# A change to a kernel

A Trainium2 kernel in raw Bass. Each change is traced through the code before it is run; then its result is given, and at the end why.

## The inputs

From the reference program:

~~~python
kernel_name = 'mk_metaformer_d1_conv_nchw128_r2_5d9802'
~~~

The reference program's inputs, by name, type and shape:

~~~text
x: float32 [4, 64, 32, 32]
L0_conv_wq: float32 [64, 64]
L0_conv_wk: float32 [64, 64]
L0_conv_wv: float32 [64, 64]
L0_conv_rel_x: float32 [4, 7]
L0_conv_rel_y: float32 [4, 7]
L0_ffn_ffn_w1: float32 [33, 19, 64, 256]
L0_ffn_ffn_b1: float32 [33, 19, 256]
L0_ffn_ffn_w2: float32 [33, 19, 256, 64]
L0_ffn_ffn_b2: float32 [33, 19, 64]
L0_ffn_wq: float32 [33, 19, 64, 64]
L0_ffn_wk: float32 [33, 19, 64, 64]
L0_ffn_wv: float32 [33, 19, 64, 64]
L0_ffn_wo: float32 [33, 19, 64, 64]
L0_ffn_attn_mask: bool [33, 19]
L0_ffn_ffn_mask: bool [33, 19]
~~~

## The kernel

This version passes the check below. Parts that the changes do not touch are left out, as marked.

~~~python
from contextlib import ExitStack
from functools import partial
import concourse.bass as bass
from concourse import mybir
F32 = mybir.dt.float32
F32R = mybir.dt.float32r
I32 = mybir.dt.int32
U32 = mybir.dt.uint32
U8 = mybir.dt.uint8
ALU = mybir.AluOpType
ACT = mybir.ActivationFunctionType
X = mybir.AxisListType.X
P = 128
C = 64
HH, WW = 32, 32
NPOS = HH * WW
COLS = 2 * NPOS
KS, PAD = 7, 3
HP, WP = HH + 2 * PAD, WW + 2 * PAD
BR, BC = 8, 16
KR, KC = BR + KS - 1, BC + KS - 1
NKEY = KR * KC
NCH, CH = 3, 103
NPAIR = 16
XROW, YROW = 64, 96
TX, TY = 32 + KC - 1, 32 + KR - 1
NBLK = NPOS // (BR * BC)
NB, NOPS, HID = 33, 19, 256
NTILE = 16
NT = 2 * NTILE
NKC = NPOS // P
SCALE = float(C) ** -0.5
LN_C_EPS, LN_T_EPS = 1e-6, 1e-5
GBANK = (2, 6, 6, 6)
QBANK, VBANK, BBANK = (0, 7, 7, 7), (6, 7, 7, 7), (2, 3, 7, 7)
W2COLS = 2 * C + 2 + 1
TWICE = ((0, 0), (1, 0), (0, 1), (1, 1))
RING = 15
CENTRE_AT = ((0, 1, 2, 3), (7, 7, 7, 7))
VAR_AT = (((4, 0), (6, 0), (4, 0), (6, 0)), ((7, 0), (7, 0), (7, 0), (5, 0)))
SPREAD_AT = ((((4, 5), 0), ((6, 7), 0), ((4, 5), 0), ((6, 7), 0)),
             (((0, 1), 0), ((2, 3), 0), ((4, 5), 0), ((5, 7), 0)))
def build(nc, x, w_qk, w_q, w_v, bias_tables, key_onehot, masks, ident, mean_mat, spread_mat, iotas,
          attn_mask, ffn_mask, attn_pack, ffn_w1, ffn_pack, out):
    with ExitStack() as ctx:
        def sb(name, shape, dt=F32):
            return ctx.enter_context(nc.sbuf_tensor(name, shape, dt))
        def sem(name):
            return ctx.enter_context(nc.semaphore(name))
        ps = ctx.enter_context(nc.psum_tensor("ps", [P, 8, 512], F32))
# ... lines 51 to 57 left out
        onehot = sb("onehot", [P, KR, WP])
# ... lines 59 to 71 left out
        sq = sb("sq", [P, COLS])
        h2 = sb("h2", [P, COLS])
        arena = sb("arena", [P, 2 * 2 * NKC * 512])
        n_v = 2 * HP * WP
        q_map = arena[:, 0:COLS].rearrange("p (a x r c) -> p a x r c", a=2, x=2, c=BC)
        q_blk = arena[:, 0:COLS].rearrange("p (a n q) -> p a n q", a=2, q=BR * BC)
        b_map = arena[:, COLS:2 * COLS].rearrange("p (a n r c) -> p a n r c", a=2, r=BR, c=BC)
        b_blk = arena[:, COLS:2 * COLS].rearrange("p (a n q) -> p a n q", a=2, q=BR * BC)
        v_pad = arena[:, 2 * COLS:2 * COLS + n_v].rearrange("p (a h w) -> p a h w", a=2, w=WP)
        prt = arena.rearrange("p (a b c q) -> p a b c q", a=2, b=2, c=NKC)
        v_st = sb("v_st", [P, 2, NCH * CH])
        v_key = sb("v_key", [P, 2, NCH, P])
        prob = sb("prob", [P, 2, 2, NCH * CH])
        prob_t = sb("prob_t", [P, 2, 2, NCH, P])
        negmax = sb("negmax", [P, 2, 2])
# ... lines 87 to 94 left out
        top8 = sb("top8", [1, 8])
        idx8 = sb("idx8", [1, 8], U32)
        wa = sb("wa", [C, 4, C])
        twice_w = sb("twice_w", [P, P])
        qk_bd = sb("qk_bd", [P, P])
        vo_bd = sb("vo_bd", [P, P])
        h_st = sb("h_st", [P, 2, 2, 2, NPOS], F32R)
        g_st = sb("g_st", [P, 2, 2, NPOS], F32R)
        h_f, g_f = h_st.bitcast(F32), g_st.bitcast(F32)
        late = sb("late", [P, 2 * COLS])
        vk = late[:, 0:COLS].rearrange("p (b c d) -> p b c d", b=2, d=P)
        pr = late[:, COLS:2 * COLS].rearrange("p (n k) -> p n k", n=2)
        h_pad = late[:, 0:n_v].rearrange("p (a h w) -> p a h w", a=2, w=WP)
        h_in = h_pad[:, :, PAD:PAD + HH, PAD:PAD + WW]
        w1d = sb("w1d", [P, HID])
        w2p = sb("w2p", [P, W2COLS])
        hid = [arena[:, t * COLS:t * COLS + COLS].rearrange("p (a b) -> p a b", a=4) for t in range(2)]
        next_steps = nc.dram_tensor("next_steps", (NOPS, NB + 1), I32, kind="Internal").ap()
        names = """x0_loaded x1_loaded eye_loaded w_loaded c_loaded m_loaded t_loaded mean_loaded s_loaded zeroed w_zeroed eps_set
            idle_set centre_ready centred centre_copied squared var_ready std_ready normed wk_turned wk_copied tab_ready tab_copied masks_set pads_set k_loaded q_ready q_copied
            v_ready v_copied bias_ready bias_added v_staged scores_ready
            negmax_ready exp_done rinv_ready probs_ready probs_turned pt_copied v_turned
            vk_copied pv_done mixed spread_ready row_turned dve_step op_max decided passed
            info_read ffn_done table_ready table_spilled table_loaded
            inv_ready normed_summed var_copied var_turned rooted aw_loaded fw_loaded fold_ready fold_a fold_d g_ready g_high g_low
            vo_ready vo_copied s_ready s_negmax s_exp s_rinv s_prob s_turned s_pt s_pv
            h_ready twice_set twice_ready twice_high twice_low key_high key_twin key_low key_low_twin
            hid_ready relu_act relu_dve hid_down summed stored""".split()
        S = {n: sem(n) for n in names}
# ... lines 124 to 128 left out
        def routing(eng):
            name = eng.engine.name
            op, entry, step, cur, last, stride, am, fm, alone, other, n_att, n_ffn, event = (
                eng.alloc_register(f"{name}_{k}")
                for k in "op entry step cur last stride am fm alone other n_att n_ffn event".split())
            for reg in (n_att, n_ffn, event, cur):
                eng.reg_mov(reg, 0)
            def sections():
                return eng.snap(n_att, min_val=0, max_val=NB) + eng.snap(n_ffn, min_val=0, max_val=NB)
            def load_next(inside=0):
                eng.wait_ge(S["table_loaded"], 16)
                eng.wait_ge(S["decided"], sections() + inside + 1)
                eng.sem_inc(S["passed"], 1)
                eng.load(op, idx8[0:1, 0:1])
                at = (eng.snap(op, min_val=0, max_val=NOPS - 1) * (NB + 1)
                      + eng.snap(cur, min_val=0, max_val=NB))
                eng.load(entry, table[0:1, bass.ds(at, 1)])
                eng.sem_inc(S["info_read"], 1)
                eng.reg_alu(step, entry, 2, op=ALU.arith_shift_right)
                eng.reg_alu(am, entry, 1, op=ALU.bitwise_and)
                eng.reg_alu(fm, entry, 2, op=ALU.bitwise_and)
                eng.reg_add(cur, step, 1)
                eng.reg_alu(cur, cur, NB, op=ALU.min)
            def do_section(work, done):
                work(eng.snap(n_att, min_val=0, max_val=NB),
                     eng.snap(n_ffn, min_val=0, max_val=NB),
                     eng.snap(event, min_val=0, max_val=NB),
                     eng.snap(eng.snap(step, min_val=0, max_val=NB - 1) * NOPS
                              + eng.snap(op, min_val=0, max_val=NOPS - 1)))
                eng.reg_add(done, done, 1)
            def run_event(attention, feed_forward):
                def section(mask, work, done):
                    with eng.If(eng.snap(mask, min_val=0, max_val=2) > 0):
                        do_section(work, done)
                section(am, attention, n_att)
                section(fm, feed_forward, n_ffn)
                eng.reg_add(event, event, 1)
                load_next()
            def run(attention, feed_forward, finish_norm=None, first=None, loads_itself=False):
                eng.reg_alu(alone, am, 1, op=ALU.logical_shift_left)
                eng.reg_alu(alone, fm, alone, op=ALU.bitwise_and)
                eng.reg_alu(alone, fm, alone, op=ALU.subtract)
                if finish_norm:
                    eng.reg_alu(other, alone, 2, op=ALU.bitwise_xor)
                    with eng.If(eng.snap(other, min_val=0, max_val=2) > 0):
                        finish_norm()
                with eng.If(eng.snap(alone, min_val=0, max_val=2) > 0):
                    do_section(first or feed_forward, n_ffn)
                    eng.reg_add(event, event, 1)
                    if not loads_itself:
                        load_next()
                eng.reg_mov(last, step)
                with eng.Fori(step, NB, stride):
                    run_event(attention, feed_forward)
                    eng.reg_alu(stride, step, last, op=ALU.subtract)
                    eng.reg_mov(last, step)
            return load_next, run, sections
# ... lines 186 to 209 left out
            def attention(a, f, ev, row):
                sp.wait_ge(S["fold_d"], a + 1)
                sp.dma_start(wa[:], attn_pack[bass.ds(row, 1)].rearrange("o c k d -> (o c) k d")
                             ).then_inc(S["aw_loaded"], 16)
            def feed_forward(a, f, ev, row):
                sp.wait_ge(S["ffn_done"], f + 1)
                for h in range(2):
                    sp.dma_start(w1d[C * h:C * h + C, :],
                                 ffn_w1[bass.ds(row, 1)].rearrange("o c k -> (o c) k")
                                 ).then_inc(S["fw_loaded"], 16)
                sp.dma_start(w2p[:], ffn_pack[bass.ds(row, 1)].rearrange("o p k -> (o p) k")
                             ).then_inc(S["fw_loaded"], 16)
# ... lines 222 to 257 left out
            def add_up(j):
                s = slice(j * 512, j * 512 + 512)
                pool.wait_ge(S["h_ready"], j + 1)
                nc.gpsimd.tensor_tensor(osum[:, s], x2f[:, s], h2[:, s], ALU.add
                                        ).then_inc(S["normed_summed"], 1)
# ... lines 263 to 267 left out
        def _(pe):
            def centre(j, bank=None):
                nc.tensor.matmul(ps[:, j if bank is None else bank, :], centre_w[:], x2f[:, j * 512:j * 512 + 512],
                                 start=True, stop=True).then_inc(S["centred"], 1)
            def variance(k, j):
                bank, at = VAR_AT[k][j]
                pe.wait_ge(S["squared"], 4 * k + j + 1)
                if k == 0 and j >= 2:
                    pe.wait_ge(S["normed"], j - 1)
                for s in range(4):
                    mm = nc.tensor.matmul(ps[32 * s:32 * s + 32, bank, at:at + P], mean_w[:, P:P + 32],
                                          sq[:, j * 512 + P * s:j * 512 + P * s + P], start=True, stop=True)
                mm.then_inc(S["var_ready"], 1)
            def spread(k, j):
                banks, at = SPREAD_AT[k][j]
                if k == 1 and j < 3:
                    pe.wait_ge(S["rooted"], 1)
                else:
                    pe.wait_ge(S["inv_ready"], 5 if k else j + 1)
                for odd in range(2):
                    for r in range(2):
                        mm = nc.tensor.matmul(ps[:, banks[r], at + P * odd:at + P * odd + P],
                                              spread_w[C * r:C * r + C, odd, :],
                                              sq[C * r:C * r + C, j * 512:j * 512 + P], start=True, stop=True)
                mm.then_inc(S["spread_ready"], 1)
            def keep_busy(bank, n):
                for i in range(n):
                    nc.tensor.matmul(ps[:, bank, 0:256], idle_in[:, 0:P], idle_in[:, 0:256],
                                     start=True, stop=True)
# ... lines 297 to 299 left out
            def tables():
                pe.wait_ge(S["t_loaded"], 48)
                pe.wait_ge(S["eye_loaded"], 16)
                nc.tensor.transpose(ps[0:C, 5, 0:C], wqk[:, C:P], eye[0:C, 0:C]).then_inc(S["wk_turned"], 1)
                for h in range(2):
                    nc.tensor.matmul(ps[C * h:C * h + C, 7, 0:TX + TY], wq_nat[:], rel_tab[:],
                                     start=True, stop=True)
            def fold_keys():
                pe.wait_ge(S["wk_copied"], 1)
                for h in range(2):
                    mm = nc.tensor.matmul(ps[C * h:C * h + C, 7, P:P + C], wq_nat[:], wk_nat[:],
                                          start=True, stop=True)
                mm.then_inc(S["tab_ready"], 1)
            def queries(j):
                pe.wait_ge(S["normed"], j + 1)
                r0 = 16 * (j % 2)
                nc.tensor.matmul(ps[:, QBANK[j], :], wqk_bd[:], h_in[:, j // 2, r0:r0 + 16, :],
                                 start=True, stop=True).then_inc(S["q_ready"], 1)
            def values(j):
                pe.wait_ge(S["normed"], 3)
                r0 = 16 * (j % 2)
                nc.tensor.matmul(ps[:, VBANK[j], :], wv_bd[:], h_in[:, j // 2, r0:r0 + 16, :],
                                 start=True, stop=True).then_inc(S["v_ready"], 1)
            def biases(a, half):
                pe.wait_ge(S["normed"], 2 + 2 * a)
                bank = BBANK[2 * a + half]
                by_row = ps[:, bank, :].rearrange("p (x n r c) -> p x n r c", x=2, n=4, r=BR)
# ... lines 327 to 339 left out
                mm.then_inc(S["bias_ready"], 1)
            pe.wait_ge(S["centre_ready"], 1)
            pe.wait_ge(S["x0_loaded"], 32)
            centre(0)
# ... lines 344 to 351 left out
            spread(0, 0)
            pe.wait_ge(S["tab_copied"], 4)
            spread(0, 1)
            centre(3)
            variance(0, 2)
            pe.wait_ge(S["centre_copied"], 1)
            queries(0)
            pe.wait_ge(S["centre_copied"], 3)
            biases(0, 0)
            variance(0, 3)
            spread(0, 2)
            pe.wait_ge(S["centre_copied"], 4)
            biases(0, 1)
            spread(0, 3)
            def turn_row(bank, src=h2):
                nc.tensor.transpose(ps[0:1, bank, 0:P], src[:, 0:1], eye[:]).then_inc(S["row_turned"], 1)
            def scores(p):
                a, hb, xb = p // 8, p % 8 // 2, p % 2
                blk = 4 * xb + hb
                if p >= 2:
                    pe.wait_ge(S["exp_done"], p - 1)
                for h in range(2):
                    nc.tensor.matmul(ps[:, 2 * xb + h, 0:NKEY], q_blk[C * h:C * h + C, a, blk, :],
                                     h_pad[C * h:C * h + C, a, BR * hb:BR * hb + KR, BC * xb:BC * xb + KC],
                                     start=True, stop=False)
                for h in range(2):
                    mm = nc.tensor.matmul(ps[:, 2 * xb + h, 0:NKEY], b_blk[C * h:C * h + C, a, blk, :],
                                          onehot[C * h:C * h + C, :, 0:KC], start=False, stop=True)
                mm.then_inc(S["scores_ready"], 1)
            def turn_values(p):
                pp = p % 2
                pe.wait_ge(S["v_staged"], p + 1)
                if p > 0:
                    pe.wait_ge(S["vk_copied"], p)
                for c in range(NCH):
                    mm = nc.tensor.transpose(ps[0:CH, 6, c * P:c * P + P],
                                             v_st[:, pp, c * CH:c * CH + CH], eye[:])
                mm.then_inc(S["v_turned"], 1)
            def turn_probs(p):
                pp = p % 2
                pe.wait_ge(S["probs_ready"], p + 1)
                if p > 0:
                    pe.wait_ge(S["pt_copied"], p)
                for h in range(2):
                    for c in range(NCH):
                        mm = nc.tensor.transpose(ps[0:CH, 4 + h, c * P:c * P + P],
                                                 prob[:, pp, h, c * CH:c * CH + CH], eye[:])
                mm.then_inc(S["probs_turned"], 1)
            def mix(p):
                pp = p % 2
                pe.wait_ge(S["pt_copied"], p + 1)
                pe.wait_ge(S["vk_copied"], p + 1)
                if p > 0:
                    pe.wait_ge(S["mixed"], p)
                for c in range(NCH):
                    for h in range(2):
                        mm = nc.tensor.matmul(ps[C * h:C * h + C, 7, 0:P],
                                              v_key[0:CH, pp, c, C * h:C * h + C],
                                              prob_t[0:CH, pp, h, c, :],
                                              start=(c == 0), stop=(c == NCH - 1))
                mm.then_inc(S["pv_done"], 1)
            load_next, run, sections = routing(pe)
            pe.wait_ge(S["k_loaded"], 32)
            pe.wait_ge(S["q_copied"], 1)
            pe.wait_ge(S["bias_added"], 2)
            scores(0)
            scores(1)
            pe.wait_ge(S["w_loaded"], 32)
            pe.wait_ge(S["normed"], 4)
            values(0)
            queries(1)
            turn_probs(0)
            pe.wait_ge(S["v_copied"], 1)
            turn_values(0)
            pe.wait_ge(S["q_copied"], 2)
            scores(2)
            values(1)
# ... lines 429 to 431 left out
            for p in range(1, NPAIR - 2):
# ... lines 433 to 447 left out
                if p == 6:
                    pe.wait_ge(S["q_copied"], 3)
                if p == 10:
                    pe.wait_ge(S["q_copied"], 4)
                scores(p + 2)
                if p < 3:
                    pe.wait_ge(S["bias_added"], p + 2)
                if p in (3, 6):
                    pe.wait_ge(S["q_copied"], 3 + p // 6)
                if p in (4, 5):
                    pe.wait_ge(S["v_copied"], p - 1)
                if p == 7:
                    pe.wait_ge(S["decided"], 1)
                if p == 10:
                    load_next()
                if p in (8, 10, 12):
                    pe.wait_ge(S["centre_copied"], p // 2 + 1)
                if p in (9, 11, 13):
                    pe.wait_ge(S["var_copied"], (p - 7) // 2)
# ... lines 467 to 471 left out
            spread(1, 0)
            spread(1, 1)
            mix(15)
            spread(1, 2)
            pe.wait_ge(S["mixed"], NPAIR)
            centre(3, 7)
            pe.wait_ge(S["h_ready"], 3)
            variance(1, 3)
            def finish_norm():
                spread(1, 3)
            def attention(a, f, ev, row):
                base = pe.snap(NT * a)
                chunks = pe.snap(4 * pe.snap(a + f))
                pe.wait_ge(S["aw_loaded"], 16 * (a + 1))
                pe.wait_ge(S["h_ready"], chunks + 3)
                pe.sem_inc(S["passed"], 1)
                for h in range(2):
# ... lines 489 to 493 left out
                def twice(c, bank):
                    for h in range(2):
                        mm = nc.tensor.matmul(ps[:, bank + h, :], twice_w[C * h:C * h + C, :],
                                              h2[C * h:C * h + C, c * 512:c * 512 + 512],
                                              start=True, stop=True)
                    mm.then_inc(S["twice_ready"], 1)
                def queries(b2, c):
                    if b2 == 1:
                        pe.wait_ge(S["g_low"], 8 * a + 4 + 2 * c)
                    s0 = b2 * NPOS + c * 512
                    nc.tensor.matmul(ps[:, GBANK[2 * b2 + c], :], qk_bd[:], h2[:, s0:s0 + 512],
                                     start=True, stop=True).then_inc(S["g_ready"], 1)
                def values(b2, cs, bank):
                    for i, c in enumerate(cs):
                        s0 = b2 * NPOS + c * P
                        mm = nc.tensor.matmul(ps[:, bank + i // 4, (i % 4) * P:(i % 4) * P + P],
                                              h2[:, s0:s0 + P], vo_bd[:], start=True, stop=True)
                    mm.then_inc(S["vo_ready"], 1)
# ... lines 512 to 598 left out
            def feed_forward(a, f, ev, row, first=False):
                chunks = pe.snap(4 * pe.snap(a + f))
                pe.wait_ge(S["fw_loaded"], 48 * (f + 1))
                def up(t, c):
                    set0 = 4 * (t % 2)
                    pe.wait_ge(S["h_ready"], chunks + t + 1)
                    for h in range(2):
                        mm = nc.tensor.matmul(ps[:, set0 + 2 * h + c, :],
                                              w1d[C * h:C * h + C, c * P:c * P + P],
                                              h2[C * h:C * h + C, t * 512:t * 512 + 512],
                                              start=True, stop=True)
                    mm.then_inc(S["hid_ready"], 1)
                def down(t):
                    set0, bank = 4 * (t % 2), t // 2
                    for i in range(2):
                        c = i ^ bank
                        pe.wait_ge(S["relu_act"], 8 * f + 2 * t + i + 1)
                        pe.wait_ge(S["relu_dve"], 8 * f + 2 * t + i + 1)
                        for h in range(2):
                            mm = nc.tensor.matmul(ps[C * h:C * h + C, set0 + bank, :],
                                                  w2p[:, c * C:c * C + C], hid[t % 2][:, 2 * h + c, :],
                                                  start=(i == 0), stop=(i == 1))
                    mm.then_inc(S["hid_down"], 1)
                up(0, 0)
                up(0, 1)
                if first:
                    up(1, 0)
                    spread(1, 3)
                    down(0)
                pe.wait_ge(S["h_ready"], chunks + 4)
                if not first:
                    up(1, 0)
# ... lines 631 to 633 left out
                up(2, 1)
                pe.wait_ge(S["h_ready"], chunks + 5)
                up(2, 0)
                down(1)
                turn_row(6)
                up(3, 1)
                pe.wait_ge(S["h_ready"], chunks + 6)
                pe.wait_ge(S["decided"], a + f + 2)
                up(3, 0)
# ... lines 643 to 646 left out
        def _(act):
            def load_table(func):
                nc.scalar.activation(spare[:, 0:1], eps_c[:, 0:1], func)
            def square(k, j):
                bank = CENTRE_AT[k][j]
                act.wait_ge(S["centred"], 4 * k + j + 1)
                nc.scalar.activation(sq[:, j * 512:j * 512 + 512], ps[:, bank, :],
                                     ACT.Square).then_inc(S["squared"], 1)
                nc.scalar.copy(xc[:, j * 512:j * 512 + 512], ps[:, bank, :]).then_inc(S["centre_copied"], 1)
            def copy_variance(j):
                act.wait_ge(S["var_ready"], 4 + j + 1)
                nc.scalar.activation(sq[:, j * 512:j * 512 + P], ps[:, 7, 0:P], ACT.Identity,
                                     bias=eps_c[:, 1:2]).then_inc(S["var_copied"], 1)
            def root_three():
                act.wait_ge(S["var_turned"], 3)
                inv = sq[:, 0:3 * 512].rearrange("p (j c) -> p j c", j=3)[:, :, 0:P]
                nc.scalar.activation(inv, inv, ACT.Sqrt).then_inc(S["rooted"], 1)
            def root(k, j):
                bank, at = VAR_AT[k][j]
                act.wait_ge(S["var_ready"], 4 * k + j + 1)
                nc.scalar.activation(sq[:, j * 512:j * 512 + P], ps[:, bank, at:at + P], ACT.Sqrt,
                                     bias=eps_c[:, k:k + 1]).then_inc(S["std_ready"], 1)
            act.dma_start(eye[:], ident).then_inc(S["eye_loaded"], 16)
            act.dma_start(x2[C:P, 0], x_parts[0][1]).then_inc(S["x0_loaded"], 16)
# ... lines 671 to 677 left out
            act.wait_ge(S["w_zeroed"], 1)
            act.wait_ge(S["wk_turned"], 1)
            nc.scalar.copy(wk_nat[:], ps[0:C, 5, 0:C]).then_inc(S["wk_copied"], 1)
            square(0, 1)
            root(0, 0)
            act.wait_ge(S["tab_ready"], 1)
            for h in range(2):
                nc.scalar.copy(tabs[C * h:C * h + C, h, :], ps[C * h:C * h + C, 7, 0:TX + TY]
                               ).then_inc(S["tab_copied"], 1)
                nc.scalar.copy(wqk_bd[C * h:C * h + C, C * h:C * h + C], ps[C * h:C * h + C, 7, P:P + C]
                               ).then_inc(S["tab_copied"], 1)
            square(0, 2)
            root(0, 1)
            act.wait_ge(S["c_loaded"], 64)
            for h in range(2):
                for y in range(2):
                    rows = slice(C * h + 32 * y, C * h + 32 * y + 32)
                    src = masks_in[rows, 0:BR].unsqueeze(2) if y else masks_in[rows, 0:BC].unsqueeze(1)
                    nc.scalar.copy(masks_xy[rows, :].rearrange("p (r c) -> p r c", c=BC),
                                   src.broadcast_to([32, BR, BC])).then_inc(S["masks_set"], 1)
            square(0, 3)
            root(0, 2)
            root(0, 3)
            load_table(ACT.Exp)
            def copy_queries(j):
                act.wait_ge(S["q_ready"], j + 1)
                r0 = 16 * (j % 2)
                nc.scalar.copy(q_map[:, j // 2, :, r0:r0 + 16, :].rearrange("p x r c -> p r x c"),
                               ps[:, QBANK[j], :].rearrange("p (r x c) -> p r x c", x=2, c=BC)
                               ).then_inc(S["q_copied"], 1)
            def copy_projected(j):
                act.wait_ge(S["v_ready"], j + 1)
                r0 = PAD + 16 * (j % 2)
                nc.scalar.copy(v_pad[:, j // 2, r0:r0 + 16, PAD:PAD + WW],
                               ps[:, VBANK[j], :].rearrange("p (r w) -> p r w", w=WW)
                               ).then_inc(S["v_copied"], 1)
            def exps(p):
                pp = p % 2
                act.wait_ge(S["negmax_ready"], p + 1)
                if p >= 2:
                    act.wait_ge(S["probs_turned"], p - 1)
                for h in range(2):
                    ins = nc.scalar.activation(prob[:, pp, h, 0:NKEY], ps[:, 2 * pp + h, 0:NKEY],
                                               ACT.Exp, bias=negmax[:, pp, h:h + 1],
                                               accum_out=rowsum[:, pp, h:h + 1])
                ins.then_inc(S["exp_done"], 1)
            def copy_turned(p):
                pp = p % 2
                act.wait_ge(S["probs_turned"], p + 1)
                if p >= 2:
                    act.wait_ge(S["pv_done"], p - 1)
                for h in range(2):
                    ins = nc.scalar.copy(prob_t[0:CH, pp, h, :, :],
                                         ps[0:CH, 4 + h, 0:NCH * P].rearrange("p (c q) -> p c q", c=NCH))
                ins.then_inc(S["pt_copied"], 1)
            load_next, run, sections = routing(act)
            copy_queries(0)
            act.wait_ge(S["zeroed"], 1)
            exps(0)
            copy_projected(0)
            exps(1)
            copy_queries(1)
            copy_turned(0)
            exps(2)
            copy_projected(1)
            for p in range(1, NPAIR - 2):
                copy_turned(p)
                if p in (3, 6):
                    copy_queries(2 + p // 6)
                if p in (4, 5):
                    copy_projected(p - 2)
                if p in (8, 10, 12):
                    square(1, p // 2 - 4)
                if p in (9, 11, 13):
                    copy_variance((p - 9) // 2)
                if p == 9:
                    load_next()
                exps(p + 2)
            copy_turned(14)
            load_table(ACT.Sqrt)
            root_three()
            copy_turned(15)
            square(1, 3)
            root(1, 3)
            load_table(ACT.Exp)
            def attention(a, f, ev, row):
                base = act.snap(NT * a)
                def twice_high(c, h, bank):
                    act.wait_ge(S["twice_ready"], 2 * a + c + 1)
                    nc.scalar.copy(h_st[:, 0, h, 0, c * 512:c * 512 + 512], ps[:, bank + h, :]
                                   ).then_inc(S["twice_high"], 1)
                def query_high(b2, c, h):
                    act.wait_ge(S["g_ready"], 4 * a + 2 * b2 + c + 1)
                    nc.scalar.copy(g_st[C * h:C * h + C, b2, h, c * 512:c * 512 + 512],
                                   ps[C * h:C * h + C, GBANK[2 * b2 + c], :]
                                   ).then_inc(S["g_high"], 1)
                def copy_values(i, b2, c0, bank, banks):
                    act.wait_ge(S["vo_ready"], 3 * a + i + 1)
                    nc.scalar.copy(vk[:, b2, c0:c0 + 4 * banks, :],
                                   ps[:, bank:bank + banks, :].rearrange("p b (c d) -> p (b c) d", c=4)
                                   ).then_inc(S["vo_copied"], 1)
                def exps(n):
                    act.wait_ge(S["s_negmax"], base + n + 1)
                    if n >= 2:
                        act.wait_ge(S["s_turned"], base + n - 1)
                    nc.scalar.activation(pr[:, n % 2, :], ps[:, 2 * (n % 2):2 * (n % 2) + 2, :],
                                         ACT.Exp, bias=negmax[:, 0, n % 2:n % 2 + 1],
                                         accum_out=rowsum[:, 0, n % 2:n % 2 + 1]
                                         ).then_inc(S["s_exp"], 1)
                def key_high(c, h):
                    rows, s0 = slice(C * h, C * h + C), c * 512
                    nc.scalar.copy(h_st[rows, 1, h, 0, s0:s0 + 512], h2[rows, NPOS + s0:NPOS + s0 + 512]
                                   ).then_inc(S["key_high"], 1)
                def key_low_twin(c, h):
                    s = slice(c * 512, c * 512 + 512)
                    act.wait_ge(S["key_low"], 4 * a + 2 * c + h + 1)
                    nc.scalar.copy(h_st[C * (1 - h):C * (1 - h) + C, 1, h, 1, s],
                                   h_f[C * h:C * h + C, 1, h, 1, s]).then_inc(S["key_low_twin"], 1)
# ... lines 796 to 831 left out
            def feed_forward(a, f, ev, row, first=False):
                act.wait_ge(S["fw_loaded"], 48 * (f + 1))
                def relu(t, i):
                    c = i ^ (t // 2)
                    act.wait_ge(S["hid_ready"], 8 * f + 2 * t + i + 1)
                    if t >= 2:
                        act.wait_ge(S["hid_down"], 4 * f + t - 1)
                    nc.scalar.activation(hid[t % 2][:, c, :], ps[:, 4 * (t % 2) + c, :], ACT.Relu,
                                         bias=w2p[:, 2 * C + c:2 * C + c + 1]).then_inc(S["relu_act"], 1)
                def store(t):
                    act.wait_ge(S["hid_down"], 4 * f + t + 1)
                    act.wait_ge(S["normed_summed"], t + 1)
                    nc.scalar.activation(h2[:, t * 512:t * 512 + 512], ps[:, 4 * (t % 2) + t // 2, :],
                                         ACT.Identity, bias=w2p[:, 2 * C + 2:2 * C + 3]
                                         ).then_inc(S["h_ready"], 1)
                for t in range(4):
                    relu(t, 0)
                    relu(t, 1)
                    if t > 0:
                        store(t - 1)
                if first:
                    load_next(1)
                store(3)
            run(attention, feed_forward, None, partial(feed_forward, first=True), True)
        @block.vector
        def _(dve):
            nc.vector.memset(idle_in[:], 0.0).then_inc(S["idle_set"], 1)
            nc.vector.memset(eps_c[:, 0:1], LN_C_EPS)
            nc.vector.memset(eps_c[:, 1:2], LN_T_EPS).then_inc(S["eps_set"], 1)
# ... lines 861 to 863 left out
            dve.wait_ge(S["eye_loaded"], 16)
            nc.vector.tensor_tensor(centre_w[:], eye[:], mean_w[:, 0:P], ALU.subtract).then_inc(S["centre_ready"], 1)
            steps = [0]
            def step(ins):
                steps[0] += 1
                ins.then_inc(S["dve_step"], 1)
                dve.wait_ge(S["dve_step"], steps[0])
            def table_kinds():
                dve.wait_ge(S["m_loaded"], 48)
                step(nc.vector.memset(ahead[:], 4.0 * NB))
                step(nc.vector.tensor_copy(kinds[:], masks8[:]))
                step(nc.vector.scalar_tensor_tensor(kinds[:, 0, :], kinds[:, 1, :], 2.0, kinds[:, 0, :],
                                                    ALU.mult, ALU.add))
            def table_ends():
                step(nc.vector.tensor_scalar(kinds[:, 1, :], kinds[:, 0, :], 0.0, 4.0 * NB,
                                             ALU.is_equal, ALU.mult))
                step(nc.vector.tensor_tensor(kinds[:, 0, :], kinds[:, 0, :], iota[:], ALU.add))
                step(nc.vector.tensor_tensor(ahead[:, 0, 0:NB], kinds[:, 0, :], kinds[:, 1, :], ALU.max))
            def table_fold(first, n):
                for i in range(first, first + n):
                    by, at = 1 << i, i % 2
                    step(nc.vector.tensor_tensor(ahead[:, 1 - at, 0:NB], ahead[:, at, 0:NB],
                                                 ahead[:, at, by:by + NB], ALU.min))
                    if 2 * by >= NB:
                        nc.vector.tensor_copy(ahead_i[:], ahead[:, 1 - at, 0:NB + 1]
                                              ).then_inc(S["table_ready"], 1)
            def inverse(k, j):
                rstd = sq[:, j * 512:j * 512 + P]
                dve.wait_ge(S["std_ready"], 5 if k else j + 1)
                nc.vector.reciprocal(rstd, rstd).then_inc(S["inv_ready"], 1)
            def turn_variance(j):
                var = sq[:, j * 512:j * 512 + P]
                dve.wait_ge(S["var_copied"], j + 1)
                nc.vector.reciprocal(var, var).then_inc(S["var_turned"], 1)
            def scale(k, j, done="normed"):
                at, (banks, c0) = j * 512, SPREAD_AT[k][j]
                dve.wait_ge(S["centre_copied"], 4 * k + j + 1)
                dve.wait_ge(S["spread_ready"], 4 * k + j + 1)
                if k == 0:
                    r0 = 16 * (j % 2)
                    dst = h_in[:, j // 2, r0:r0 + 16, :].rearrange("p (b r) w -> p b r w", b=2)
                else:
                    dst = h2[:, at:at + 512].rearrange("p (b r w) -> p b r w", b=2, w=WW)
                nc.vector.tensor_tensor(dst,
                                        xc[:, at:at + 512].rearrange("p (b r w) -> p b r w", b=2, w=WW),
                                        ps[:, banks[0]:banks[1] + 1:banks[1] - banks[0], c0:c0 + 256]
                                        .rearrange("p b (r w) -> p b r w", w=WW),
                                        ALU.mult).then_inc(S[done], 1)
            inverse(0, 0)
            inverse(0, 1)
            dve.wait_ge(S["pads_set"], 1)
            scale(0, 0)
            scale(0, 1)
            inverse(0, 2)
            def add_bias(a, half):
                dve.wait_ge(S["bias_ready"], 2 * a + half + 1)
                cols = slice(8 * half, 8 * half + 8)
                nc.vector.tensor_tensor(
                    b_map[:, a, :, :, cols],
                    ps[:, BBANK[2 * a + half], :].rearrange("p (n r c) -> p n r c", r=BR, c=8),
                    masks_xy.rearrange("p (n r c) -> p n r c", n=1, r=BR)[:, :, :, cols]
                    .broadcast_to([P, NBLK, BR, 8]), ALU.add).then_inc(S["bias_added"], 1)
            dve.wait_ge(S["masks_set"], 4)
            add_bias(0, 0)
            inverse(0, 3)
            scale(0, 2)
            add_bias(0, 1)
            scale(0, 3)
            def maxima(p):
                pp = p % 2
                dve.wait_ge(S["scores_ready"], p + 1)
                nc.vector.tensor_reduce(negmax[:, pp, :], ps[:, 2 * pp:2 * pp + 2, 0:NKEY], X, ALU.max,
                                        negate=True).then_inc(S["negmax_ready"], 1)
            def normalise(p):
                pp = p % 2
                dve.wait_ge(S["exp_done"], p + 1)
                nc.vector.reciprocal(rinv[:, pp, :], rowsum[:, pp, :]).then_inc(S["rinv_ready"], 1)
                dve.wait_ge(S["rinv_ready"], p + 1)
                for h in range(2):
                    ins = nc.vector.tensor_scalar(prob[:, pp, h, 0:NKEY], prob[:, pp, h, 0:NKEY],
                                                  rinv[:, pp, h:h + 1], None, ALU.mult)
                ins.then_inc(S["probs_ready"], 1)
            def copy_values(p):
                pp = p % 2
                dve.wait_ge(S["v_turned"], p + 1)
                if p >= 2:
                    dve.wait_ge(S["pv_done"], p - 1)
                nc.vector.tensor_copy(v_key[0:CH, pp, :, :],
                                      ps[0:CH, 6, 0:NCH * P].rearrange("p (c d) -> p c d", c=NCH)
                                      ).then_inc(S["vk_copied"], 1)
            def add_mixed(p):
                b2, hb, xb = p // 8, p % 8 // 2, p % 2
                dve.wait_ge(S["pv_done"], p + 1)
                win = x2[:, b2:b2 + 1, BR * hb:BR * hb + BR, BC * xb:BC * xb + BC]
                nc.vector.tensor_tensor(win, win,
                                        ps[:, 7, 0:P].rearrange("p (a r c) -> p a r c", a=1, c=BC),
                                        ALU.add).then_inc(S["mixed"], 1)
            def decide(n, bank, ev=None):
                dve.wait_ge(S["row_turned"], n + 1)
                if ev is not None:
                    dve.wait_ge(S["info_read"], readers * ev + readers)
                dve.sem_inc(S["passed"], 1)
                row = ps[0:1, bank, 0:NOPS]
                nc.vector.max(top8[:], row).then_inc(S["op_max"], 1)
                dve.wait_ge(S["op_max"], n + 1)
                dve.sem_inc(S["passed"], 1)
                nc.vector.max_index(idx8[:], top8[:], row).then_inc(S["decided"], 1)
            load_next, run, sections = routing(dve)
            maxima(0)
            maxima(1)
            normalise(0)
            copy_values(0)
            normalise(1)
            maxima(2)
            copy_values(1)
            add_mixed(0)
            for p in range(1, NPAIR - 2):
                normalise(p + 1)
                copy_values(p + 1)
                if p < 3:
                    add_bias(1, p - 1)
                if p == 7:
                    decide(0, 7)
                maxima(p + 2)
                add_mixed(p)
# ... lines 989 to 1000 left out
                        for at in range(2):
                            ins = nc.vector.tensor_copy(twice_w[C * h:C * h + C, C * at:C * at + C],
                                                        eye[C * h:C * h + C, C * h:C * h + C])
                    ins.then_inc(S["twice_set"], 1)
            turn_variance(2)
            normalise(15)
            copy_values(15)
            add_mixed(14)
            scale(1, 0, "h_ready")
            scale(1, 1, "h_ready")
            add_mixed(15)
            scale(1, 2, "h_ready")
            def finish_norm():
                inverse(1, 3)
                scale(1, 3, "h_ready")
            def attention(a, f, ev, row):
                base = dve.snap(NT * a)
                chunks = dve.snap(4 * dve.snap(a + f))
                def twice_low(c, h, bank):
                    s = slice(c * 512, c * 512 + 512)
                    dve.wait_ge(S["twice_high"], 4 * a + TWICE.index((c, h)) + 1)
                    nc.vector.tensor_tensor(h_st[:, 0, h, 1, s], ps[:, bank + h, :], h_f[:, 0, h, 0, s],
                                            ALU.subtract).then_inc(S["twice_low"], 1)
                def query_low(b2, c, h):
                    dve.wait_ge(S["g_high"], 8 * a + 4 * b2 + 2 * c + h + 1)
                    s = slice(c * 512, c * 512 + 512)
                    nc.vector.tensor_tensor(g_st[C * (1 - h):C * (1 - h) + C, b2, h, s],
                                            ps[C * h:C * h + C, GBANK[2 * b2 + c], :],
                                            g_f[C * h:C * h + C, b2, h, s], ALU.subtract
                                            ).then_inc(S["g_low"], 1)
                def maxima(n):
                    dve.wait_ge(S["s_ready"], base + n + 1)
                    nc.vector.tensor_reduce(negmax[:, 0, n % 2:n % 2 + 1],
                                            ps[:, 2 * (n % 2):2 * (n % 2) + 2, :],
                                            mybir.AxisListType.XY, ALU.max, negate=True
                                            ).then_inc(S["s_negmax"], 1)
                def normalise(n):
                    dve.wait_ge(S["s_exp"], base + n + 1)
                    nc.vector.reciprocal(rinv[:, 0, n % 2:n % 2 + 1], rowsum[:, 0, n % 2:n % 2 + 1]
                                         ).then_inc(S["s_rinv"], 1)
                    dve.wait_ge(S["s_rinv"], base + n + 1)
                    nc.vector.tensor_scalar(pr[:, n % 2, :], pr[:, n % 2, :],
                                            rinv[:, 0, n % 2:n % 2 + 1], None, ALU.mult
                                            ).then_inc(S["s_prob"], 1)
                def split_key(c, h):
                    rows, s0 = slice(C * h, C * h + C), c * 512
                    s, cols = slice(s0, s0 + 512), slice(NPOS + s0, NPOS + s0 + 512)
                    nc.vector.tensor_copy(h_st[C * (1 - h):C * (1 - h) + C, 1, h, 0, s], h2[rows, cols]
                                          ).then_inc(S["key_twin"], 1)
                    dve.wait_ge(S["key_high"], 4 * a + 2 * c + h + 1)
                    nc.vector.tensor_tensor(h_st[rows, 1, h, 1, s], h2[rows, cols],
                                            h_f[rows, 1, h, 0, s], ALU.subtract).then_inc(S["key_low"], 1)
                def store(g):
                    s = slice(g * 512, g * 512 + 512)
                    dve.wait_ge(S["s_pv"], 4 * a + g + 1)
                    dve.wait_ge(S["normed_summed"], g + 1)
                    nc.vector.tensor_copy(h2[:, s], ps[:, 7, :]).then_inc(S["h_ready"], 1)
                    dve.wait_ge(S["h_ready"], chunks + 5 + g)
                    nc.vector.tensor_tensor(osum[:, s], h2[:, s], x2f[:, s], ALU.add).then_inc(S["summed"], 1)
                dve.wait_ge(S["fold_ready"], a + 1)
# ... lines 1061 to 1097 left out
                def relu(t, i):
                    c = i ^ (t // 2)
                    dve.wait_ge(S["hid_ready"], 8 * f + 2 * t + i + 1)
                    if t >= 2:
                        dve.wait_ge(S["hid_down"], 4 * f + t - 1)
                    nc.vector.tensor_scalar(hid[t % 2][:, 2 + c, :], ps[:, 4 * (t % 2) + 2 + c, :],
                                            w2p[:, 2 * C + c:2 * C + c + 1], 0.0, ALU.add, ALU.max
                                            ).then_inc(S["relu_dve"], 1)
                def add_up(t):
                    s = slice(t * 512, t * 512 + 512)
                    dve.wait_ge(S["h_ready"], chunks + 5 + t)
                    nc.vector.tensor_tensor(osum[:, s], h2[:, s], x2f[:, s], ALU.add).then_inc(S["summed"], 1)
# ... lines 1110 to 1126 left out
def constants():
# ... lines 1128 to 1152 left out
    iotas = np.tile(4.0 * np.arange(NB, dtype=np.float32), (NOPS, 1))
    return key_onehot, masks, ident, mean_mat, spread_mat, iotas
def kernel(x, L0_conv_wq, L0_conv_wk, L0_conv_wv, L0_conv_rel_x, L0_conv_rel_y,
# ... lines 1156 to 1164 left out
    half = rel_x.shape[0]
# ... lines 1166 to 1196 left out
    handles = {k: nc.dram_tensor(f"in_{k}", a.shape, mybir.dt.from_np(a.dtype), kind="ExternalInput").ap()
               for k, a in arrays.items()}
    out = nc.dram_tensor("out", x.shape, F32, kind="ExternalOutput").ap()
# ... lines 1200 to 1203 left out
~~~

## The check

Each version is built for the chip and then run in the instruction-level simulator with its race detector on. The run must end, and the outputs must be finite and agree with the reference within bounds. A version can fail by a data race, a semaphore race, a deadlock, NaN or inf, wrong values, a read of memory that it has not written, or a refusal by the build. The simulator fills memory that was never written with NaN and refuses most reads of bytes that still belong to an earlier tile. The race detector takes semaphore waits and drains, with what follows from them, as order. Queue order serves between TensorE's matmuls and transposes, except in the row-tile case below; on another engine it does not order a compute instruction's write after an earlier compute instruction's read, whatever the distance. It also counts as data races, when nothing orders them, two engines on one PSUM bank and 32-partition quadrant, reads included; two matmuls from different row tiles of one tiling mode into one bank and quadrant; and two Pool instructions in which different Q7 cores both read or both write the same 16 partitions, the cores being counted from each operand's start partition. A wait on an engine's compute instruction covers its earlier compute instructions. Most reads of SBUF or PSUM bytes last written under another tensor's name are refused, padding included.

## Change 1, to the kernel above

~~~diff
--- before.py
+++ after.py
@@ -75,9 +75,12 @@
         n_v = 2 * HP * WP
         q_map = arena[:, 0:COLS].rearrange("p (a x r c) -> p a x r c", a=2, x=2, c=BC)
         q_blk = arena[:, 0:COLS].rearrange("p (a n q) -> p a n q", a=2, q=BR * BC)
-        b_map = arena[:, COLS:2 * COLS].rearrange("p (a n r c) -> p a n r c", a=2, r=BR, c=BC)
-        b_blk = arena[:, COLS:2 * COLS].rearrange("p (a n q) -> p a n q", a=2, q=BR * BC)
-        v_pad = arena[:, 2 * COLS:2 * COLS + n_v].rearrange("p (a h w) -> p a h w", a=2, w=WP)
+        h_st = sb("h_st", [P, 2, 2, 2, NPOS], F32R)
+        b_st = h_st[:, 0].rearrange("p w a (n q) -> p w a n q", q=BR * BC)
+        b_map = b_st.rearrange("p w a n (r c) -> p w a n r c", c=BC)
+        b_top = h_st.bitcast(F32)[:, 0].rearrange("p w a (n r c) -> p w a n r c", r=BR, c=BC)
+        k_st = h_st[:, 1, 0, :, 0:NKEY].rearrange("p w (r c) -> p w r c", c=KC)
+        v_pad = arena[:, COLS:COLS + n_v].rearrange("p (a h w) -> p a h w", a=2, w=WP)
         prt = arena.rearrange("p (a b c q) -> p a b c q", a=2, b=2, c=NKC)
         v_st = sb("v_st", [P, 2, NCH * CH])
         v_key = sb("v_key", [P, 2, NCH, P])
@@ -98,7 +101,6 @@
         twice_w = sb("twice_w", [P, P])
         qk_bd = sb("qk_bd", [P, P])
         vo_bd = sb("vo_bd", [P, P])
-        h_st = sb("h_st", [P, 2, 2, 2, NPOS], F32R)
         g_st = sb("g_st", [P, 2, 2, NPOS], F32R)
         h_f, g_f = h_st.bitcast(F32), g_st.bitcast(F32)
         late = sb("late", [P, 2 * COLS])
@@ -111,7 +113,7 @@
         hid = [arena[:, t * COLS:t * COLS + COLS].rearrange("p (a b) -> p a b", a=4) for t in range(2)]
         next_steps = nc.dram_tensor("next_steps", (NOPS, NB + 1), I32, kind="Internal").ap()
         names = """x0_loaded x1_loaded eye_loaded w_loaded c_loaded m_loaded t_loaded mean_loaded s_loaded zeroed w_zeroed eps_set
-            idle_set centre_ready centred centre_copied squared var_ready std_ready normed wk_turned wk_copied tab_ready tab_copied masks_set pads_set k_loaded q_ready q_copied
+            idle_set centre_ready centred centre_copied squared var_ready std_ready normed wk_turned wk_copied tab_ready tab_copied masks_set pads_set k_loaded keys_set q_ready q_copied
             v_ready v_copied bias_ready bias_added v_staged scores_ready
             negmax_ready exp_done rinv_ready probs_ready probs_turned pt_copied v_turned
             vk_copied pv_done mixed spread_ready row_turned dve_step op_max decided passed
@@ -374,9 +376,10 @@
                     nc.tensor.matmul(ps[:, 2 * xb + h, 0:NKEY], q_blk[C * h:C * h + C, a, blk, :],
                                      h_pad[C * h:C * h + C, a, BR * hb:BR * hb + KR, BC * xb:BC * xb + KC],
                                      start=True, stop=False)
-                for h in range(2):
-                    mm = nc.tensor.matmul(ps[:, 2 * xb + h, 0:NKEY], b_blk[C * h:C * h + C, a, blk, :],
-                                          onehot[C * h:C * h + C, :, 0:KC], start=False, stop=True)
+                for part in range(2):
+                    for h in range(2):
+                        mm = nc.tensor.matmul(ps[:, 2 * xb + h, 0:NKEY], b_st[C * h:C * h + C, part, a, blk, :],
+                                              k_st[C * h:C * h + C, part], start=False, stop=(part == 1))
                 mm.then_inc(S["scores_ready"], 1)
             def turn_values(p):
                 pp = p % 2
@@ -411,9 +414,9 @@
                                               start=(c == 0), stop=(c == NCH - 1))
                 mm.then_inc(S["pv_done"], 1)
             load_next, run, sections = routing(pe)
-            pe.wait_ge(S["k_loaded"], 32)
+            pe.wait_ge(S["keys_set"], 2)
             pe.wait_ge(S["q_copied"], 1)
-            pe.wait_ge(S["bias_added"], 2)
+            pe.wait_ge(S["bias_added"], 4)
             scores(0)
             scores(1)
             pe.wait_ge(S["w_loaded"], 32)
@@ -451,7 +454,7 @@
                     pe.wait_ge(S["q_copied"], 4)
                 scores(p + 2)
                 if p < 3:
-                    pe.wait_ge(S["bias_added"], p + 2)
+                    pe.wait_ge(S["bias_added"], 2 * p + 4)
                 if p in (3, 6):
                     pe.wait_ge(S["q_copied"], 3 + p // 6)
                 if p in (4, 5):
@@ -475,8 +478,10 @@
             spread(1, 2)
             pe.wait_ge(S["mixed"], NPAIR)
             centre(3, 7)
+            keep_busy(6, 1)
             pe.wait_ge(S["h_ready"], 3)
             variance(1, 3)
+            keep_busy(6, 2)
             def finish_norm():
                 spread(1, 3)
             def attention(a, f, ev, row):
@@ -695,6 +700,9 @@
                     src = masks_in[rows, 0:BR].unsqueeze(2) if y else masks_in[rows, 0:BC].unsqueeze(1)
                     nc.scalar.copy(masks_xy[rows, :].rearrange("p (r c) -> p r c", c=BC),
                                    src.broadcast_to([32, BR, BC])).then_inc(S["masks_set"], 1)
+            act.wait_ge(S["k_loaded"], 32)
+            for part in range(2):
+                nc.scalar.mul(k_st[:, part], onehot[:, :, 0:KC], 1.0 - 2 * part).then_inc(S["keys_set"], 1)
             square(0, 3)
             root(0, 2)
             root(0, 3)
@@ -730,6 +738,14 @@
                     ins = nc.scalar.copy(prob_t[0:CH, pp, h, :, :],
                                          ps[0:CH, 4 + h, 0:NCH * P].rearrange("p (c q) -> p c q", c=NCH))
                 ins.then_inc(S["pt_copied"], 1)
+            def copy_values(p):
+                pp = p % 2
+                act.wait_ge(S["v_turned"], p + 1)
+                if p >= 2:
+                    act.wait_ge(S["pv_done"], p - 1)
+                nc.scalar.copy(v_key[0:CH, pp, :, :],
+                               ps[0:CH, 6, 0:NCH * P].rearrange("p (c d) -> p c d", c=NCH)
+                               ).then_inc(S["vk_copied"], 1)
             load_next, run, sections = routing(act)
             copy_queries(0)
             act.wait_ge(S["zeroed"], 1)
@@ -738,10 +754,13 @@
             exps(1)
             copy_queries(1)
             copy_turned(0)
+            copy_values(0)
             exps(2)
             copy_projected(1)
+            copy_values(1)
             for p in range(1, NPAIR - 2):
                 copy_turned(p)
+                copy_values(p + 1)
                 if p in (3, 6):
                     copy_queries(2 + p // 6)
                 if p in (4, 5):
@@ -754,6 +773,7 @@
                     load_next()
                 exps(p + 2)
             copy_turned(14)
+            copy_values(15)
             load_table(ACT.Sqrt)
             root_three()
             copy_turned(15)
@@ -846,8 +866,11 @@
                                          ).then_inc(S["h_ready"], 1)
                 for t in range(4):
                     relu(t, 0)
+                    if first and t == 1:
+                        act.wait_ge(S["h_ready"], 4)
+                        store(0)
                     relu(t, 1)
-                    if t > 0:
+                    if t > 1 or (t == 1 and not first):
                         store(t - 1)
                 if first:
                     load_next(1)
@@ -918,11 +941,15 @@
             def add_bias(a, half):
                 dve.wait_ge(S["bias_ready"], 2 * a + half + 1)
                 cols = slice(8 * half, 8 * half + 8)
+                raw = ps[:, BBANK[2 * a + half], :].rearrange("p (n r c) -> p n r c", r=BR, c=8)
                 nc.vector.tensor_tensor(
-                    b_map[:, a, :, :, cols],
-                    ps[:, BBANK[2 * a + half], :].rearrange("p (n r c) -> p n r c", r=BR, c=8),
+                    b_map[:, 0, a, :, :, cols], raw,
                     masks_xy.rearrange("p (n r c) -> p n r c", n=1, r=BR)[:, :, :, cols]
                     .broadcast_to([P, NBLK, BR, 8]), ALU.add).then_inc(S["bias_added"], 1)
+                dve.wait_ge(S["bias_added"], 4 * a + 2 * half + 1)
+                nc.vector.scalar_tensor_tensor(
+                    b_map[:, 1, a, :, :, cols], b_top[:, 0, a, :, :, cols], -1e29, raw,
+                    ALU.max, ALU.subtract).then_inc(S["bias_added"], 1)
             dve.wait_ge(S["masks_set"], 4)
             add_bias(0, 0)
             inverse(0, 3)
@@ -943,14 +970,6 @@
                     ins = nc.vector.tensor_scalar(prob[:, pp, h, 0:NKEY], prob[:, pp, h, 0:NKEY],
                                                   rinv[:, pp, h:h + 1], None, ALU.mult)
                 ins.then_inc(S["probs_ready"], 1)
-            def copy_values(p):
-                pp = p % 2
-                dve.wait_ge(S["v_turned"], p + 1)
-                if p >= 2:
-                    dve.wait_ge(S["pv_done"], p - 1)
-                nc.vector.tensor_copy(v_key[0:CH, pp, :, :],
-                                      ps[0:CH, 6, 0:NCH * P].rearrange("p (c d) -> p c d", c=NCH)
-                                      ).then_inc(S["vk_copied"], 1)
             def add_mixed(p):
                 b2, hb, xb = p // 8, p % 8 // 2, p % 2
                 dve.wait_ge(S["pv_done"], p + 1)
@@ -972,14 +991,11 @@
             maxima(0)
             maxima(1)
             normalise(0)
-            copy_values(0)
             normalise(1)
             maxima(2)
-            copy_values(1)
             add_mixed(0)
             for p in range(1, NPAIR - 2):
                 normalise(p + 1)
-                copy_values(p + 1)
                 if p < 3:
                     add_bias(1, p - 1)
                 if p == 7:
@@ -1004,7 +1020,6 @@
                     ins.then_inc(S["twice_set"], 1)
             turn_variance(2)
             normalise(15)
-            copy_values(15)
             add_mixed(14)
             scale(1, 0, "h_ready")
             scale(1, 1, "h_ready")
~~~

### Trace

1. The diff, hunk by hunk.
   - Views: `h_st` (F32R, [P,2,2,2,1024]) is allocated earlier. `b_st`/`b_map` are `h_st[:,0]`, `b_top` is its fp32 bitcast, `k_st` is `h_st[:,1,0,:,0:NKEY]`, and `v_pad` moves to `arena[:, COLS:COLS+n_v]`.
   - The old `h_st` line goes, and semaphore `keys_set` is added.
   - `scores`: two bias matmuls become four, over `b_st` and `k_st`.
   - PE waits: `keys_set` 2, `bias_added` 4, then `2*p+4`.
   - `keep_busy(6,1)` and `keep_busy(6,2)` are added around `variance(1,3)`.
   - ACT: two `mul` into `k_st` after `k_loaded` 32. `copy_values` moves from DVE to ACT. `store(0)` moves earlier in the `first` feed-forward.
   - DVE: `add_bias` gains a second instruction, and `copy_values` is removed.

2. Shapes. `h_st[:,0]` is [P,2,2,1024], so `b_st` has p,w=2,a=2,n=8,q=128. `b_map` splits q by c=16 into r=8. `b_top` rearranges `(n r c)` with r=8,c=16, giving n=8. The pattern in `b_map` is "p w a n (r c)", as `b_st` has five dims; it fits. `k_st`: KR=14, KC=22, NKEY=308; `h_st[:,1,0,:,0:308]` is [P,2,308], split to [P,2,14,22]. Fits.

3. Does `add_bias` keep matching shapes? `b_map[:,0,a,:,:,cols]` is [P,8,8,8]. `raw` has 512 columns in (n r c) with r=8,c=8, so n=8. The mask slice is [P,1,8,8], broadcast to [P,8,8,8]. All agree. `b_top[:,0,a,:,:,cols]` matches too.

4. Arithmetic. Part 0 is B = round(raw+mask) in F32R. Part 1 is max(B,-1e29) - raw. The key table is multiplied by 1.0 for part 0 and -1.0 for part 1. The sum is B·K - (max(B,-1e29)-raw)·K. Where unmasked, B - B + raw = raw. Where masked, B is near the mask value (about -1e30 if below -1e29), and B + 1e29 + raw stays about -9e29, still strongly negative. That is finite, provided the mask constant (in the unseen `constants`) is of that size. If it were about -1e30, the residual suppresses the key. The clamp constant suggests such a value, but the line is left out. Is the mask for a block position that selects one-hot columns? Each key has one x row and one y row, so adding two masked values gives about -2e30, finite.

5. Can one score element combine both signs of huge terms? Part 0 adds -1e30, part 1 adds +1e29 per masked row. The net is negative in any order. fp32 holds 1e30 far below 3.4e38, so there is no inf. F32R rounding of 1e29 leaves 0.9e30 intact in magnitude. Products with one-hot zero are zero. Fine.

6. Is the F32R matmul legal beside an fp32 one in one accumulation group? The q·h_pad matmul is fp32 with `start=True, stop=False`; the F32R ones follow with `start=False`. PSUM accumulates fp32 in both cases and the `has_written` bits belong to PSUM, as the Trainium skill's PSUM page says, so mixing dtypes across the group is not refused there. Both operands of the new matmuls are F32R. Their moving shape is [64,14,22] = 308 columns, below 512.

7. Row tiles. The h=0 matmul reads rows 0-63 and h=1 rows 64-127, into banks `2*xb+h`, so different row tiles use different banks. Order for xb=0: bank 0, 1 (q), 0, 1 (part 0), 0, 1 (part 1). In each bank the row tile is always the same h. No collision. `stop` is false at part 0 and true at part 1, one group per bank.

8. Producers of F32R bytes. `b_map` and `k_st` are written through F32R views by DVE and ACT, so a check that F32R operands be produced as F32R is satisfied. `b_top` reads the F32 bitcast of the same tensor name; `h_f` already exists in that form. No other-name read.

9. DVE scalar_tensor_tensor inputs: `b_top` in SBUF and `raw` in PSUM. Only one PSUM tensor input, which the PSUM page allows. It reads what the preceding DVE instruction wrote; the wait `bias_added` at `4a+2half+1` orders it. Calls in order: (0,0) increments 1,2; (0,1) 3,4; (1,0) 5,6; (1,1) 7,8. Waits are 1, 3, 5, 7. Correct: before (0,1), increment 2 might be unfinished, so a wait of 3 needs both 2 and its own. Same engine increments in order.

10. PE waits. Before `scores(0)`: 4 means both halves of a=0 done. In the loop p=1: `2*1+4=6`, p=2: 8. Earlier values were 3 and 4 for halves 1 and 2. Matching. `add_bias(1,p-1)` is issued on DVE at p=1,2 after `normalise(p+1)`; `bias_ready` comes from biases in left-out lines at passing positions. Scores for a=1 begin at p=8, long after 8. The wait after `scores(p+2)` at p=1 sits where it did; DVE's `add_bias(1,0)` needs `normalise(2)`, not PE beyond `scores(2)`. It also frees bank 7 (`BBANK`=(2,3,7,7)) since both DVE reads are covered by the even count.

11. Banks 2 and 3 for a=0 biases: `scores(1)` writes banks 2, 3 after `bias_added` 4, hence after both raw reads. Good.

12. `k_st` writes on ACT: `onehot[:, :, 0:KC]` needs `k_loaded` 32 (same total as before). Output part 0 and 1 disjoint. `nc.scalar.mul` out [P,14,22], in [P,14,22]. Who issues the onehot DMA? Lines left out; earlier PE waited on the same 32, so 32 is the complete count. Can it deadlock if the DMA is queued on ACT after this? The DMA lines are not shown; ACT dma lines 671-677 precede this point. If it is issued by SP or Pool, it might be after a wait on an ACT result. SP's load list is in left-out lines, and it cannot be settled; the PE waited for it before `scores(0)`, while ACT now waits before `square(0,3)`. A DMA placed behind `normed` would be unlikely.

13. The `h_st` lifetime. Old writers are in `attention` (twice_high, key_high, twins), after PE finished `scores(15)`. Do these writes come after the reads of `b_st`? `twice_high` on ACT waits `twice_ready`, a PE increment after scores in PE order, so covered. `key_high` on ACT writes `h_st[rows,1,h,0,...]`: for h=0 that is the `k_st` bytes. ACT has waited `centred`/`var_ready`(1,3) after scores(15) on PE. DVE `split_key` writes likewise after `spread_ready`, which follows. Pool/other writers: partly left out, but DVE waits on `pv_done` of pair 15 cover scores(15). Is `h_st` also memset or used earlier? `h_pad` is in `late`, not `h_st`. Fine.

14. `v_pad` at `arena[COLS: COLS+n_v]`: COLS=2048, n_v=2*38*38=2888, up to 4936 of 8192. Formerly 4096 to 6984. `q_map` holds 0..2047, no overlap. The zero padding is written by lines that go through `v_pad` (not shown), and `zeroed` orders it. `hid[1]` at 2048..4095 now overlaps `v_pad`, where formerly it overlapped `b_map`; `hid[0]` overlaps `q_map`. The first relu writes to `hid[1]` in a first feed-forward come from ACT `relu(1,0)` and DVE `relu(1,0)`. Readers of `v_pad` are the v_st staging (probably Pool or DMA) incrementing `v_staged`; PE waits `v_staged` in `turn_values(15)` before `mix(15)`, and ACT/DVE wait on later PE work. So ordered. `prt` covers the entire arena in either layout; same reasoning.

15. ACT `copy_values` and PE order. ACT sequence: copy_queries(0), exps(0), copy_projected(0), exps(1), copy_queries(1), copy_turned(0), copy_values(0), exps(2), copy_projected(1), copy_values(1), then the loop. PE: scores 0,1, values(0), queries(1), turn_probs(0), wait `v_copied` 1, turn_values(0), wait `q_copied` 2, scores(2), values(1), left-out 429-431. `copy_values(0)` needs `v_turned` 1: turn_values(0) needs `v_staged` 1, which needs the projected values of rows for pair 0; `v_copied` 1 done by ACT earlier. Closed. exps(2) needs maxima(2), scores(2): PE order is fine. `copy_values(1)` needs turn_values(1), which needs `vk_copied` 1 (done). Staging pair 1 needs row window 0..13, from the first half only. If turn_values(1) sits in 429-431 or the loop's 433-447 depends on ACT's `copy_turned(1)`, a cycle is possible: ACT waits on `v_turned` 2 before `copy_turned(1)`. DVE formerly did `copy_values(1)` before `add_mixed(0)`, so turn_values(1) could not depend on mixed 1. Could it depend on `pt_copied` 2? turn_probs(1) waits `pt_copied` 1 only, mix(1) comes in the loop for p=1.

16. Loop: ACT at p does copy_turned(p), copy_values(p+1), ..., exps(p+2). DVE at p did normalise(p+1), copy_values(p+1), maxima(p+2). turn_values(p+1) must therefore precede what maxima(p+2) needs or be independent; PE does `scores(p+2)` at the end of the shown part. copy_values(p+1) with p+1≥2 waits `pv_done` p, i.e. mix(p-1), before. Mix(p-1) needs `mixed` p-1, from add_mixed(p-2) on DVE, before maxima(p+1)... and DVE's `maxima(p+1)` requires scores(p+1), independent of copy_values(p+1). `normalise(p+1)` needs exp(p+1), earlier on ACT. So if PE turn_values(p+1) comes before any wait on ACT work beyond copy_turned(p), it closes. PE waits in the region such as `probs_ready` come from DVE, which wait on exps already issued. `copy_queries`, `square`, `copy_variance` follow copy_values in ACT; PE waits for those after scores(p+2). turn_values(p+1) at p=3 needs staging of pair 4 etc.; `v_copied` 3 is waited at p=4 and pair 8 is staged later at p+1=8. Closed apart from omitted order.

17. Ends. p runs 1..13, so copy_values reaches 14; then copy_values(15) after copy_turned(14), before root_three. On DVE it was between normalise(15) and add_mixed(14). It waits `v_turned` 16 and `pv_done` 14. root_three waits `var_turned` 3 from DVE's turn_variance(2), before normalise(15). PE's turn_values(15) is in 467-471, before spread(1,0) that waits `rooted`. Is mix(14) dependent on copy_turned(14)? Done earlier. `probs_ready` 16 needs exps(15), done at p=13. No cycle.

18. WAR on `v_key`: ACT waits `pv_done` p-1 for slot pp. PE writes bank 6 after? turn_values(p) waits `vk_copied` p, ACT's read. `vk_copied` counts one per pair, one engine. Banks: ACT reads bank 6 while PE writes other banks; spread(1,1) uses banks 6,7 after `rooted`, which ACT issues after copy_values(15). Does copy_values by ACT finish in order? `rooted` follows it on the same engine, and a wait covers earlier instructions. Padding: copy_values reads columns 0:384 in bank 6, rows 0:103, all written by three transposes. DVE's former bank-6 ordering is no longer needed. Fine.

19. `keep_busy(6,1)` writes bank 6 columns 0:256, all quadrants, after `mixed` 16 and centre(3,7). Who reads bank 6? SPREAD_AT[1][1] = banks (6,7)? The table is `SPREAD_AT[1]` = ((0,1),(2,3),(4,5),(5,7)), so spread(1,1) uses 2,3. Step 18's bank claim is corrected: spread(1,0..2) uses 0-5, and bank 6's last reader is ACT copy_values(15). PE passed `vk_copied` 16 in mix(15) before. So keep_busy is ordered. Bank 6 next use: `up(1,·)` writes 4..7, `up` with start=True; turn_row(6) later. In `attention`, VBANK-like uses are PE writes. Same PE queue, full-row matmuls versus h-row tiles (up: rows 64h): keep_busy uses a whole-array K=128, then row tile (64) matmuls: "two row tiles of one tiling mode" does not apply between modes.

20. `variance(1,3)` uses VAR_AT[1][3]=(5,0), untouched by keep_busy in bank 6. `squared` 8 is ACT. `idle_in` [*,256] must be initialised; `idle_set` exists. Good. Is `idle_in` still idle at that point, not reused? Its allocation is left out; DVE writes it once in the shown part.

21. Early `store(0)` when first: ACT runs relu(0,0), relu(0,1), relu(1,0), waits `h_ready` 4, store(0), relu(1,1). Formerly relu(1,1) preceded store(0). store(0) waits `hid_down` 1 and `normed_summed` 1. PE order when first: up(0,0), up(0,1), up(1,0), spread(1,3), down(0), then `h_ready` wait chunks+4 = 4, then omitted 631-633 (probably up(1,1) and others). down(0) needs relu_act 2, relu_dve 2; ACT gave its two and DVE its two before. DVE: relu(0,·), relu(1,0)? and finish_norm in omitted 1110-1126: scale(1,3) gives `h_ready` 4, needing spread(1,3), std_ready 5 (ACT root(1,3) earlier). Not dependent on store(0) or relu(1,1). No cycle.

22. Why the `h_ready` 4 wait: `h_ready` is incremented by DVE scale and ACT store. Without it, 4 could be met by either. With it, store(0)'s increment makes 5 after 4; unambiguous. The wait is by ACT on DVE. PE's `h_ready` waits at chunks+4 then cannot be met by the store. Formerly relu(1,1) depended on up(1,1) after that PE wait, giving the order. Closed.

23. store(0) writes `h2[:,0:512]`. Readers: up(0,·) on PE (done, `hid_down` covers), Pool `add_up(0)` (`normed_summed` 1), and turn_row reading h2 column 0 later in PE. scale(1,3) writes h2 columns 1536.. only. PSUM: store(0) reads bank 0 (`4*0+0`); up(2,·) writes set0=0 banks 0..3. The PE waits `h_ready` chunks+5 between up(2,1) and up(2,0): up(2,1) writes banks 1,3; up(2,0) writes 0,2 after. Still protected. down(0) with h column tiles into bank 0; spread(1,3) uses banks 5 and 7: relu(1,0) on ACT reads bank 4 and on DVE bank 6. up(1,0) writes 4 and 6, spread writes 5,7. up(1,1) writes 5,7 after `h_ready` 4. Closed.

24. The same `store` with chunk count in Pool `add_up(j)`: waits `h_ready` j+1. For j=3, 4 is scale's. Good. `summed` add_up(t) on DVE waits chunks+5+t; store(0) earlier cannot reorder counts: store(0),(1),(2),(3) remain in order. At t=1 not repeated for `first`: condition t>1 or not first. Loop t=2 stores 1. Correct.

25. Semaphore count: one more name. The count stays below the 256 on the core, of which some are reserved. SBUF: sizes unchanged, as `h_st` only moves. The F32R matmul may need even inner counts or rules; the Trainium skill does not say, and 22 columns are even.

26. `masks_set`/`keys_set` neighbours: ACT `square(0,3)` is delayed only by the key load. `keys_set` 2 covers both muls. PE reads `k_st` after. DVE's `b_map` writes touch `h_st[:,0]`, ACT's `h_st[:,1]`: disjoint.

27. Forecast. The riskiest new access is the reuse of `h_st` for biases, closed by `pe.wait_ge(S["bias_added"], 4)` and, later, by `pv_done` and `twice_ready` ahead of its rewriting. Remaining risks are the unseen mask magnitude and PE lines 433-447 against ACT's new `copy_values`. No printed line leads to a failure; a pass is expected.

Verdict before the run: it passes the check (chance of passing: 77 in 100).

### Result

The version passed the check. It also gave the right result on a Trainium2 chip.

## Why change 1 passed

A near version failed with a semaphore race:

~~~text
SemaphoreRace: Activation (I-2801) increments semaphore 180:h_ready from 4 to 5 and is not ordered after PE (I-1252)'s wait for it >= 4, which can be met by DVE (I-3640) (incremented it to 4) and also by this update: on hardware the wait may pass after either.
~~~

From that version to this one:

~~~diff
--- before.py
+++ after.py
@@ -868,4 +868,5 @@
                     relu(t, 0)
                     if first and t == 1:
+                        act.wait_ge(S["h_ready"], 4)
                         store(0)
                     relu(t, 1)
~~~

The riskiest place is the moved `store(0)` in the first feed-forward. It increments `h_ready`, which DVE's `scale(1, 3, "h_ready")` also raises, from 3 to 4. PE meanwhile holds `pe.wait_ge(S["h_ready"], chunks + 4)` before its fourth `up`.

In the kernel before the change, `store(0)` came after `relu(1, 1)`. That waits `hid_ready` 4, which is the fourth `up` and so is issued after PE's wait, and the store could not be what released PE. Moving the store ahead of `relu(1, 1)` removes that protection. `down(0)`, which the store does wait for through `hid_down`, precedes PE's wait.

`act.wait_ge(S["h_ready"], 4)` puts it back: ACT's increment can come only once DVE's has made the count 4, so it takes 4 to 5 and cannot be what meets the wait.

The near version differs by that line alone. Its message names the ACT increment from 4 to 5 and PE's wait for `>= 4`, which either DVE's or ACT's update can meet. That the wait is the `chunks + 4` one with `chunks` 0 is likely; the message prints no source line.

The rule, that an increment which a wait did not count but by which it can also be met must be ordered after the wait or after the increments it counted, is read from the message; the check's text only lists a semaphore race among the failures.

The trace in hindsight. The forecast was right. Step 22 decided it: it names the two engines that raise `h_ready` and the wait that separates them.

Step 16's "PE waits for those after scores(p+2)" is false in part: `q_copied` 3 at p=6 and 4 at p=10 are waited for before `scores(p + 2)`. Step 18's "spread(1,1) uses banks 6,7" is false; they are (2, 3), as step 19 corrects. Step 26's "delayed only by the key load" omits the two `nc.scalar.mul`. Step 14's "of 8192" is false: with `NKC` 8, `arena` has `2 * 2 * NKC * 512`, that is 16384, columns, so `v_pad` still fits. Step 10's "not PE beyond `scores(2)`" is false: on DVE `add_bias(1, 0)` follows `add_mixed(0)`, which waits `pv_done` 1, and no `mix(0)` stands before `scores(2)` on PE.

Steps 4, 12, 15, 16, 17 and 21 rested on left-out lines: mask size, the key load's queue, the place of `turn_values`, DVE's order. The pass settles these for the checked run, and the chip's result was right too.

To carry over. When an increment of a semaphore that two engines raise is moved earlier, check whether it can now meet another engine's pending wait, and which dependency used to keep it behind that wait.
